# A change to a kernel

A Trainium2 kernel in Tile. Each change is traced through the code before it is run; then its result is given, and at the end why.

## The inputs

From the reference program:

~~~python
kernel_name = 'mk_conv_preact_d2_conv_nchw96_9f5660'
~~~

The reference program's inputs, by name, type and shape:

~~~text
x: float32 [4, 96, 128, 128]
L0_conv_in_w: float32 [192, 96]
L0_conv_in_b: float32 [192]
L0_conv_dw_w: float32 [192, 1, 3, 3]
L0_conv_dw_b: float32 [192]
L0_conv_x_proj_weight: float32 [4, 8, 192]
L0_conv_dt_projs_weight: float32 [4, 192, 6]
L0_conv_dt_projs_bias: float32 [4, 192]
L0_conv_A_logs: float32 [768, 1]
L0_conv_Ds: float32 [768]
L0_conv_ln_w: float32 [192]
L0_conv_ln_b: float32 [192]
L0_conv_out_w: float32 [96, 192]
L0_conv_out_b: float32 [96]
L1_conv_w_conv2: float32 [96, 96, 3, 3]
L1_conv_aw1: float32 [96, 96, 3, 3]
L1_conv_aw2: float32 [96, 96, 3, 3]
L1_conv_aw3: float32 [96, 96, 3, 3]
L1_conv_w_full: float32 [96, 192, 1, 1]
L1_conv_b_full: float32 [96]
L1_conv_sc1: float32 []
L1_conv_sc2: float32 []
L1_conv_res_coef: float32 []
L1_conv_nc1: float32 []
L1_conv_nc2: float32 []
~~~

## The kernel

This version passes the check below. Parts that the changes do not touch are left out, as marked.

~~~python
import math
from contextlib import ExitStack
import concourse.bass as bass
import concourse.tile as tile
from concourse import mybir
from concourse.masks import make_identity
from concourse._compat import with_exitstack
F32 = mybir.dt.float32
BF16 = mybir.dt.bfloat16
AF = mybir.ActivationFunctionType
ALU = mybir.AluOpType
AX = mybir.AxisListType
PSUM = bass.MemoryType.PSUM
DRAM = bass.MemoryType.DRAM
C = 96
H = W = 128
# ... lines 17 to 27 left out
TW = 4
NP = TW + 2
TN = W // TW
PB = TN + 1
PP = PB * TW
AA = 2.0
AR = 12
LR = 4
# ... lines 36 to 38 left out
NV = W // 3
# ... lines 40 to 48 left out
RS = SN // W
# ... lines 50 to 84 left out
):
    nc = tc.nc
    NB = x.shape[0]
# ... lines 88 to 90 left out
    def load(src, name):
        t = const.tile(list(src.shape), F32, name=name, tag=name)
        nc.sync.dma_start(t, src)
        return t
    def load_inner(src, name, pool=const):
        t = pool.tile([128, 2] + list(src.shape[2:]), F32, name=name, tag=name)
        for p, j, c0, c1, at in ((0, 0, 0, 96, 0), (96, 1, 0, 32, 0), (0, 1, 32, 96, 1), (64, 1, 32, 96, 1)):
# ... lines 98 to 100 left out
    with tc.tile_pool(name="wx", bufs=1) as wx:
# ... lines 102 to 108 left out
        for _, ch, g, p, n in HALVES:
# ... lines 110 to 127 left out
        at = 32 * q + 16
# ... lines 129 to 152 left out
    def combine(ps, stats, mat, name, mv=None):
# ... lines 154 to 157 left out
        p1 = bank(ps)[:n, 0:2]
        nc.tensor.matmul(p1, lhsT=mat, rhs=mv, start=True, stop=True)
        r = small.tile([n, 2], F32, name=name, tag=name)
        nc.vector.tensor_copy(r, p1)
        d2 = small.tile([n, 1], F32, name=f"d2{n}", tag=f"d2{n}")
        nc.vector.tensor_sub(d2, mv[:, 0:1], r[:, 0:1])
        nc.vector.tensor_mul(d2, d2, d2)
        p2 = bank(ps)[:n, 0:2]
# ... lines 166 to 182 left out
    def other_weights():
# ... lines 184 to 187 left out
        with (
            tc.tile_pool(name="w0", bufs=1, side="right") as w0,
            tc.tile_pool(name="ps0", bufs=1, space=PSUM, side="right") as ps0,
# ... lines 191 to 234 left out
        return ps.tile([128, CH], F32, name="bank", tag="bank")
# ... lines 236 to 253 left out
    class Later:
        def __init__(self):
            self.queue = []
        def __call__(self, f, chunks=0):
            self.queue.append((chunks, f))
        def tick(self):
            due = [f for k, f in self.queue if k == 0]
            self.queue = [(k - 1, f) for k, f in self.queue if k]
            for f in due:
                f()
        def flush(self):
            while self.queue:
                self.tick()
# ... lines 267 to 269 left out
        before = {}
# ... lines 271 to 281 left out
    def chain(*gens):
        for g in gens:
            yield from g
    def drain(gen):
        for _ in gen:
            pass
    def project_weights(pool):
        ws = []
        with tc.tile_pool(name="wq", bufs=1, side="left") as pq:
# ... lines 291 to 322 left out
            taps = dram.tile([KK + 1, H * PW], F32, name="taps", bufs=1)
# ... lines 324 to 330 left out
        stats = pool.tile([C, NCH, 6], F32, name="stats", tag="stats")
# ... lines 332 to 345 left out
    def project(b, weights, mv, beside, zb, xrows, ps):
        ws, taps = weights
        SP = ZR * PW + 2
        last = H // ZR - 1
        with tc.tile_pool(name="a2", bufs=2, side="left") as p2:
# ... lines 351 to 403 left out
                def f():
                    nc.scalar.activation(to, v, AF.Tanh)
                    later(lambda: nc.vector.scalar_tensor_tensor(
                        to, to, 1.0, v, ALU.add, ALU.mult
                    ))
                by_table.append([2, f])
            def tick(cost):
                later.tick()
                for e in by_table[:]:
                    e[0] -= 1
                    if e[0] < 0:
                        by_table.remove(e)
                        e[1]()
                return cost
# ... lines 418 to 555 left out
            drain(beside)
    def softplus(dst, src, bias):
        nc.scalar.activation(dst, src, AF.Softplus, bias=bias)
    def ssm_scan(zb, xrows, yms, ready):
        with (
            tc.tile_pool(name="b1", bufs=1, side="right") as p1,
            tc.tile_pool(name="bps", bufs=1, space=PSUM, side="right") as ps,
# ... lines 563 to 778 left out
    def ssm_output(b, yms, xnew, stats, ps, side, turned):
        with tc.tile_pool(name="c2", bufs=2, side=side) as p2:
# ... lines 781 to 792 left out
            def sums(c, j):
                sq, pm = sums_of[c]
                for g in range(4):
                    rhs = sq if g % 2 else ys[c][:, j]
                    nc.tensor.matmul(
                        pm[32 * g : 32 * g + 32],
                        lhsT=mean192[:, 0:32],
                        rhs=rhs[:, bass.ts(g // 2, CH)],
                        start=(j == 0),
                        stop=(j == 1),
                    )
                if j == 0:
                    squares(c, 1)
# ... lines 806 to 863 left out
            for c in range(NS + 2):
                new, old = c < NS, c - 2 if c >= 2 else None
                mid = c - 1 if 1 <= c <= NS else None
# ... lines 867 to 888 left out
                if old is not None:
                    scaled(old, 1, po)
                    load_y(c + 1)
                if new:
                    sums(c, 1)
                yield 1.4
                if old is not None:
                    nc.sync.dma_start(xnew[:, bass.ts(old, SN)], near.pop(old)[turned])
                yield 1.4
# ... lines 898 to 904 stand in the diff
            def piece(t):
                if t < NS:
                    y = p4.tile([C, SN], F32, name="xn")
                    nc.sync.dma_start(y, xnew[:, bass.ts(t, SN)])
                    ahead.append(y)
            for i in range(3):
                piece(i)
            gs, mv = combine(ps, stats.rearrange("p c s -> p (c s)"), gmean, "gs")
# ... lines 913 to 934 left out
            p1 = ExitStack()
            p2 = p1.enter_context(tc.tile_pool(name="n1", bufs=2, side=side))
# ... lines 937 to 952 left out
            p2 = pools.enter_context(tc.tile_pool(name="n2", bufs=2, side=side))
# ... lines 954 to 992 left out
            rs, rh, half = col("rs", 2), col("rh", 2), col("half", 2)
# ... lines 994 to 1002 left out
            for m, s in ((scale, shift), (up[:, 0:1], up[:, 1:2]), (low[:, 0:1], low[:, 1:2])):
                nc.vector.scalar_tensor_tensor(s, m, shift0, s, ALU.mult, ALU.add)
                nc.vector.tensor_scalar(m, m, a, None, ALU.mult)
            nc.vector.tensor_scalar(low[:, 0:1], low[:, 0:1], 1.0, None, ALU.add)
            thr = kept[:, 8:9]
            nc.vector.reciprocal(thr, a)
            nc.vector.scalar_tensor_tensor(thr, shift0, -1.0, thr, ALU.mult, ALU.mult)
# ... lines 1010 to 1023 stand in the diff
                piece(i + 3)
# ... lines 1025 to 1031 stand in the diff
                        )
                        k, parts = TW * R, 2
                    else:
                        h = p2.tile([C, RS * PW], F32, name=f"half{side_}")
# ... lines 1036 to 1038 left out
                        k, parts = RS, 1
# ... lines 1040 to 1078 left out
    def pair_weights():
        four, nine, taps = [], [], []
        with tc.tile_pool(name="wq", bufs=2, side="right") as pw:
# ... lines 1082 to 1093 left out
            for i, g in enumerate(taps):
                g = g.rearrange("p h w j o -> p h w (j o)")
                wt = pw.tile([C, 3, NP, 2 * C], F32, name="wt")
                s = pw.tile([C, 3, 2 * C], F32, name="s")
                products_weights(wt, g, s)
                for made, t in ((four, wt), (nine, g)):
                    wd = dram.tile(
# ... lines 1101 to 1105 left out
    def stacked_weights(pool, wd, name, eng=nc.sync):
# ... lines 1107 to 1117 left out
    PAIRS = ((0, 5), (1, 3), (2, 4))
    PAIR = {i: k for k, pair in enumerate(PAIRS) for i in pair}
    SLOT = {i: pair.index(i) for pair in PAIRS for i in pair}
    FOUR = ((1, 0), (3, 32), (2, 64), (4, 96))
    TWO = ((0, 64), (5, 96))
    def product_stack(pool, wd, name, eng=nc.sync):
        n = wd.shape[3]
        w1 = pool.tile([128, NP, n], F32, name=f"{name}1", tag=f"{name}1")
        w2 = pool.tile([128, NP, n], F32, name=f"{name}2", tag=f"{name}2")
        w3 = pool.tile([128, 2, n], F32, name=f"{name}3", tag=f"{name}3")
        eng.dma_start(w1[0:96], wd[:, 0])
        eng.dma_start(w1[96:128], wd[64:96, 1])
        for h in (1, 2):
            eng.dma_start(w2[64 * h - 64 : 64 * h], wd[0:64, h])
        for j, of in enumerate((FOUR, TWO)):
            for i, p in of:
                eng.dma_start(w3[p : p + 32, j], wd[64:96, 2, i])
        return w1, w2, w3
    def padded(t, r):
        v = t[:, : r * PP].rearrange("p (h w) -> p h w", w=PP)
        nc.gpsimd.memset(v[:, :, W + 1 : PP], 0.0)
        nc.gpsimd.memset(v[:, :, 0:1], 0.0)
        nc.gpsimd.memset(t[:, r * PP :], 0.0)
        return v[:, :, 1 : W + 1]
# ... lines 1142 to 1165 stand in the diff
                outer, v[:, :, 2 * PB : 2 * PB + 2 * TN], -a2, v[:, :, 1 : 1 + 2 * TN],
                ALU.mult, ALU.add,
# ... lines 1168 to 1178 stand in the diff
            x2 = pool.tile([p, most, 2, PB], F32, name="x2", bufs=1)[:, :r]
            nc.scalar.mul(x4, t[:, : r * PP], a2)
# ... lines 1181 to 1196 stand in the diff
        v = t[:, : r * PP].rearrange("p (h x) -> p h x", x=PP)
        def x(k):
            return v[:, :, k : k + W - TW + 1 : TW]
        def made():
            f = pool.tile([C, 6, r, TN], F32, name="diff", bufs=1)
            pl = pool.tile([C, NP, r * TN], F32, name="pl")
            stt = nc.vector.scalar_tensor_tensor
            for k in range(TW):
                stt(f[:, k], x(k), -AA * AA, x(k + 2), ALU.mult, ALU.add)
# ... lines 1206 to 1216 left out
    def store_planes(eng, m, r0, r, pl):
        to = m[:, :, r0 + 1 : r0 + 1 + r].rearrange("c i h t -> c i (h t)")
        eng.dma_start(to, pl)
    def pairs_of(ps):
        return ps.tile([128, 2, CH], F32, name="two", tag="two")
    def products(ps, jobs, ws, later, evac, threes=False, fill=()):
# ... lines 1223 to 1258 left out
        outer, sums = evac
        fill = iter(fill)
# ... lines 1261 to 1265 left out
        to = {0: a[:, 0], 5: a[:, 1]}
        for i, _ in TWO:
# ... lines 1268 to 1276 left out
        to = {1: a[:, 0], 3: a[:, 1], 2: b[:, 0], 4: b[:, 1]}
        for i, _ in FOUR:
# ... lines 1279 to 1328 left out
    class Taps:
        def __init__(self, ps, later, pool, slots, taps):
            self.ps, self.later, self.pool, self.slots = ps, later, pool, slots
            self.taps = [(k, min(k + taps, KK)) for k in range(0, KK, taps)]
            self.sm = pool.tile([C, KK, C], F32, name="sm")
            self.rings = [pool.tile([128, 3, slots, PW], F32, name=f"ring{i}") for i in range(2)]
            for t in self.rings:
                nc.gpsimd.memset(t[:, :, :, 0:1].rearrange("p r i w -> p (r i) w"), 0.0)
            self.groups, self.todo, self.rest = 0, [], ()
# ... lines 1338 to 1385 left out
        def complete(self, rows):
            while self.groups < NG and GROUP * (self.groups + 1) <= rows:
                for ks in self.taps:
                    kept = {}
                    for m in (0, 1):
                        self.todo.append(
                            lambda g=self.groups, m=m, ks=ks, kept=kept: self.turned(g, m, ks, kept)
                        )
                    self.todo.append(
                        lambda g=self.groups, ks=ks, kept=kept: self.multiplied(g == 0, ks, kept)
                    )
                self.groups += 1
        def some(self, n):
            for _ in range(n):
# ... lines 1400 to 1405 stand in the diff
                self.later.flush()
            flat = self.sm.rearrange("p t o -> p (t o)")
            sc = 1.0 / math.sqrt(C * KK)
            mx = col("mx")
            nc.vector.reduce_max(mx, flat, AX.X)
            nc.vector.tensor_scalar(mx, mx, -sc, None, ALU.mult)
            den = col("den")
            nc.scalar.activation(flat, flat, AF.Exp, scale=sc, bias=mx, accum_out=den)
# ... lines 1414 to 1420 stand in the diff
                for w in range(3):
                    nc.tensor.transpose(pT[:, w * C : (w + 1) * C], self.sm[:, 3 * h + w], ident)
                nc.vector.tensor_copy(v[:, h].rearrange("p w o -> p (w o)"), pT)
            wt = self.flat(0)[0:C, : 3 * NP * C].rearrange("p (h i o) -> p h i o", h=3, i=NP)
# ... lines 1425 to 1430 stand in the diff
        def __init__(self, ps, later, pool):
            self.ps, self.later, self.pool = ps, later, pool
            self.taps = [(0, 5), (5, KK)]
            self.sm = pool.tile([C, KK, C], F32, name="sm")
            self.rings = [
                pool.tile([128, 2, AR, PW], F32, name=f"ring{i}", tag=f"ring{i}") for i in range(2)
            ]
            for t in self.rings:
                nc.gpsimd.memset(t[:, :, :, W:PW], 0.0)
            self.todo, self.rest = [], ()
# ... lines 1441 to 1444 left out
        def both(self, s, g, ks, kept):
# ... lines 1446 to 1465 left out
        def complete(self, s, r):
            for ks in self.taps:
                groups = [{} for _ in range(r // 6)]
                for g, kept in enumerate(groups):
                    self.todo.append(
                        lambda g=g, ks=ks, kept=kept: self.both(s, g, ks, kept)
                    )
                self.todo.append(
                    lambda ks=ks, groups=groups: self.multiplied(s == 0, ks, *groups)
                )
    def last_32(img, m, v, c0, r, k):
        r0, r = r
        def f():
            if m:
                for i in range(v.shape[1]):
                    nc.vector.bn_stats(img.c2a[96:128, k + i], v[96:128, i])
                to = img.c2d[64:96, r0 * W : (r0 + r) * W]
            else:
                to = img.vd[64:96, (r0 + 1) * PW : (r0 + 1 + r) * PW]
            to = to.rearrange("c (h w) -> c h w", h=r)
            for i in range(v.shape[1]):
                nc.sync.dma_start(to[:, 3 * i : 3 * i + v.shape[2]], v[96:128, i])
        return f
    def first_64(img, m, t, parts, chunks, k):
        def f():
            if m:
                for p, e, v, _ in parts:
                    for i in range(v.shape[1]):
                        nc.vector.bn_stats(img.c2b[p:e, k + i], v[:, i])
            for q, (r0, r) in enumerate(chunks):
                if m:
                    to = img.c2d[0:64, r0 * W : (r0 + r) * W]
                else:
                    to = img.vd[0:64, (r0 + 1) * PW : (r0 + 1 + r) * PW]
                nc.sync.dma_start(to, t[64 * q : 64 * q + 64, : to.shape[1]])
        return f
    def pair_sets(img, taps, later, pool, rows, inputs, convolve, lift):
# ... lines 1503 to 1505 left out
        per = rows // 3
        for s, chunks in enumerate(strips_of(rows)):
            for m in (0, 1):
                read = []
                for q, (r0, r) in enumerate(chunks):
                    read.append(inputs(c, q))
                    c += 1
                    jobs = [(0, 128, 0, read[q], r * W)]
                    to = [(0, 128, taps.rows(m, r0, r, 1), r)]
                    v = taps.rows(m, r0, r, 1 if m else 0)
                    then = last_32(img, m, v, 0, (r0, r), per * (2 * s + q))
                    yield from convolve(jobs, m, to, then)
                    yield from taps.some(2)
                jobs = [
# ... lines 1520 to 1528 left out
                else:
                    to = [
                        (64 * i, 64 * i + 64, by_threes(v[64 * i : 64 * i + 64, :r], r), r)
                        for i, r in enumerate(rs)
                    ]
                rest = convolve(jobs, m, to, first_64(img, m, t, to, chunks, per * s))
                if m and sum(chunks[-1]) == H:
                    taps.rest = rest
                    later.flush()
                else:
                    yield from rest
                    inputs(c, 2)
# ... lines 1541 to 1720 stand in the diff
            todo = [(m, c) for s in strips_of(3) for m in (0, 1) for c in s]
            maps = (img.x1d, img.x2d)
            raw = {}
            def load(c):
                if c in raw or c >= len(todo):
                    return
                m, (r0, r) = todo[c]
# ... lines 1728 to 1741 left out
            def convolve(jobs, m, to, then):
# ... lines 1743 to 1757 left out
                def out():
                    for p, e, v, r in to:
                        of = pc[p:e, : r * W].rearrange("p (h w) -> p h w", w=W)
                        nc.scalar.copy(v, by_threes(of, r))
                    later(then)
                later(out)
            for c in range(3):
                load(c)
# ... lines 1766 to 1790 stand in the diff
        ob = out[img.b].rearrange("c h w -> c (h w)")
        with (
            tc.tile_pool(name="f1", bufs=1, side=side) as p1,
            tc.tile_pool(name="f3", bufs=2, side=side) as p3,
        ):
            so, _ = combine(ps, img.ost.rearrange("p c s -> p (c s)"), mean96, "so")
# ... lines 1797 to 1807 left out
            halves = ((mva[96:128], m96[96:128]), (mvb, mrows[img.mapped]))
# ... lines 1809 to 1872 left out
    class Image:
        def __init__(self, b):
            self.b = b
            self.xnew = dram.tile([C, L], F32, name="xnew", bufs=3)
            self.x1p, self.x2p, self.vp = planes[b % 2]
            self.x1d, self.x2d, self.vd = maps if b == 0 else (None, None, None)
# ... lines 1879 to 1885 stand in the diff
            n = NSTRIP
            self.c2a, self.c2b, self.ost = (
                istats[self.b % 2].tile([p, k, 6], F32, name=m, tag=m)
                for m, p, k in (("c2a", 128, 4 * n), ("c2b", 128, 2 * n), ("ost", C, H // 4))
            )
        def norm(self, yms, ps, side):
            yield from ssm_output(self.b, yms, self.xnew, self.stats, ps, side, self.b > 0)
# ... lines 1893 to 1902 stand in the diff
    zb, yms = (
        [dram.tile(shape, F32, name=f"{n}{p}", tag=f"{n}{p}", bufs=1) for p in range(npair)]
        for n, shape in (("zb", [2, 2 * C, NU, H, UW]), ("yms", [2, 2 * C, L]))
    )
    xrows = [
        dram.tile([2, 2, 3 * RANK + 6, L], BF16, name=f"xrows{b}", tag=f"xrows{b}", bufs=1)
        for b in range(NB)
# ... lines 1910 to 1923 left out
    psl = early.enter_context(tc.tile_pool(name="psl", bufs=3, space=PSUM, side="left"))
    last = ssm_scan(zb, xrows, yms, ready)
    with tc.tile_pool(name="wp", bufs=1, side="left") as wp:
        stats = {}
        stats[0], run = image_stats(0, wp)
        weights = project_weights(wp)
        with tc.tile_pool(name="a0", bufs=8, side="right") as p2:
            drain(run(p2, 8, nc.sync))
        first = len(traced())
        others = other_weights()
        for images, pace in (([0], 0.25), ([1], 0.75), ([2, 3], 1.35)):
            left = projections(images, weights, stats, wp, psl)
            if images[0] == 0:
                next(left)
                next(others)
                made = pair_weights()
# ... lines 1940 to 1942 left out
                maps = [new_map(n) for n in ("x1d", "x2d", "vd")]
                planes = [
                    [new_planes(f"{n}{i}") for n in ("x1p", "x2p", "vp")] for i in range(2)
                ]
                four, nine = next(made)
# ... lines 1948 to 1953 left out
            drain(left)
    istats = [ctx.enter_context(tc.tile_pool(name="istats0", bufs=1, side="left"))]
    imgs = {0: Image(0)}
    imgs[0].begin()
    left = chain(imgs[0].norm(yms[0][0], psl, "left"), imgs[0].split(psl, "left"))
    co_run(left, last, 0.5)
    drain(left)
    left = direct_maps(imgs[0], psl)
    co_run(left, last, 1.15)
    drain(last)
    in_order(first)
# ... lines 1965 to 1972 stand in the diff
    )
    co_run(left, light, 1.0)
    drain(left)
    early.close()
    const = ctx.enter_context(tc.tile_pool(name="const2", bufs=1, side="left"))
    wful = load(w_full, "wful")
    m96 = filled(1.0 / C, "m96", 128, 128)
    mrows = []
    for i, rows in enumerate((H // 2, H // 2 + 1)):
        mrows.append(const.tile([128, 128], F32, name=f"mrows{i}", tag=f"mrows{i}"))
        nc.vector.memset(mrows[i][0:64], rows / (H * C))
        nc.vector.memset(mrows[i][64:128], (H - rows) / (H * C))
# ... lines 1985 to 2008 stand in the diff
    def arr(name):
        return np.asarray(inputs[name])
    def halves(a):
        a = a.reshape(a.shape[:-1] + (2, C))
        return np.moveaxis(a, -1, 0)
    def taps(a):
# ... lines 2015 to 2019 left out
    for at, k in ((0, 0), (8, 2), (32, 1), (40, 3)):
# ... lines 2021 to 2070 left out
~~~

## The check

Each version is built for the chip and then run in the instruction-level simulator with its race detector on. The run must end, and the outputs must be finite and agree with the reference within bounds. A version can fail by a data race, a semaphore race, a deadlock, NaN or inf, wrong values, a read of memory that it has not written, or a refusal by the build. The simulator fills memory that was never written with NaN and refuses most reads of bytes that still belong to an earlier tile. Tile gives a tile its slot at its first write; tiles of one tag take their slots in the order in which the code first writes them, while other ready work may be reordered; a deadlock over slots is found when the kernel is built. The race detector takes semaphore waits and drains, with what follows from them, as order. Queue order serves between TensorE's matmuls and transposes, except in the row-tile case below; on another engine it does not order a compute instruction's write after an earlier compute instruction's read, whatever the distance. It also counts as data races, when nothing orders them, two engines on one PSUM bank and 32-partition quadrant, reads included; two matmuls from different row tiles of one tiling mode into one bank and quadrant; and two Pool instructions in which different Q7 cores both read or both write the same 16 partitions, the cores being counted from each operand's start partition. A wait on an engine's compute instruction covers its earlier compute instructions. Most reads of SBUF or PSUM bytes last written under another tensor's name are refused, padding included.

## Change 1, to the kernel above

~~~diff
--- before.py
+++ after.py
@@ -898,7 +898,7 @@
                 if new:
                     rows(c)
                 yield 1.4
-    def split_norm(xnew, x1d, x2d, stats, keep, cnt, ps, side, planes, vector):
+    def split_norm(xnew, x1d, x2d, stats, keep, cnt, ps, side, planes, vector, done):
         with ExitStack() as pools:
             p4 = pools.enter_context(tc.tile_pool(name="n4", bufs=3, side=side))
             ahead = []
@@ -1010,14 +1010,18 @@
             keep.update(up=up, low=low, thr=thr, scale=scale, shift=shift)
             def stored(i, m, h):
                 if planes:
-                    return planes_of(
-                        later, p2, h, RS, lambda pl: store_planes(nc.sync, m, i * RS, RS, pl),
-                        vector=vector(i, m is x2d),
-                    )
+                    def then(pl):
+                        store_planes(nc.sync, m, i * RS, RS, pl)
+                        done[m is x2d] = (i + 1) * RS
+                    return planes_of(later, p2, h, RS, then, vector=vector(i, m is x2d))
                 at = (i * RS + 1) * PW
                 return lambda: nc.scalar.dma_start(m[:, at : at + RS * PW], h)
-            half = [p2.tile([C, RS * PP], F32, name=f"half{j}", bufs=1) for j in range(2)] if planes else []
-            for h in half:
+            half = [
+                [p2.tile([C, RS * PP], F32, name=f"half{j}{k}", bufs=1) for k in range(2 - j)]
+                for j in range(2)
+                if planes
+            ]
+            for h in sum(half, []):
                 nc.gpsimd.memset(h.rearrange("p (a b) -> p a b", b=PB)[:, :, TN:PB], 0.0)
             for i in range(NS):
                 y = ahead.pop(0)
@@ -1025,7 +1029,7 @@
                 for side_, m in ((0, x1d), (1, x2d)):
                     op = ALU.is_le if side_ else ALU.is_gt
                     if planes:
-                        h = half[side_]
+                        h = half[side_][i % len(half[side_])]
                         v, to = (
                             t.rearrange("p (a b) -> p a b", b=b)[:, :, 0:TN]
                             for t, b in ((y, TN), (h, PB))
@@ -1142,24 +1146,21 @@
     def planes_of(later, pool, t, r, then, most=RS, vector=False, bufs=2, p=C):
         a2 = AA * AA
         v = t[:, : r * PP].rearrange("p (h x) -> p h x", x=PP)
-        def made():
-            f = pool.tile([p, most, 6 * TN + 4], F32, name="diff", bufs=1)[:, :r]
-            pl = pool.tile([p, NP, most * TN], F32, name="pl", bufs=bufs)[:, :, : r * TN]
-            at, out = 0, []
-            for n in (2 * PB, 2 * TN, 2 * PB):
-                out.append(f[:, :, at : at + n])
-                at += n
-            return out, pl
-        def sums(eng, mid, outer, pl):
+        def planes(name, bufs):
+            pl = pool.tile([p, NP, most * TN], F32, name=name, bufs=bufs)[:, :, : r * TN]
+            return pl, [pl[:, i].rearrange("p (h t) -> p h t", t=TN) for i in range(NP)]
+        def sums(eng, mid, outer, to):
             f1, f2 = mid[:, :, 0:TN], mid[:, :, PB : PB + TN]
             f3, f0 = outer[:, :, 0:TN], outer[:, :, TN:]
             for i, op, x, y in (
                 (1, eng.tensor_add, f2, f1), (2, eng.tensor_sub, f2, f1),
                 (0, eng.tensor_sub, f2, f0), (5, eng.tensor_sub, f3, f1),
             ):
-                op(pl[:, i].rearrange("p (h t) -> p h t", t=TN), x, y)
+                op(to[i], x, y)
         def at_once():
-            (mid, outer, df), pl = made()
+            f = pool.tile([p, most, 6 * TN + 4], F32, name="diff", bufs=1)[:, :r]
+            mid, outer, df = f[:, :, : 2 * PB], f[:, :, 2 * PB : 130], f[:, :, 130:]
+            pl, to = planes("plv", 1)
             stt = nc.vector.scalar_tensor_tensor
             stt(mid, v[:, :, : 2 * PB], -a2, v[:, :, 2 * PB :], ALU.mult, ALU.add)
             stt(
@@ -1168,11 +1169,8 @@
             )
             nc.vector.tensor_sub(df, v[:, :, 2 * PB :], v[:, :, : 2 * PB])
             for i, f in ((3, AA), (4, -AA)):
-                stt(
-                    pl[:, i].rearrange("p (h t) -> p h t", t=TN),
-                    df[:, :, 0:TN], f, df[:, :, PB : PB + TN], ALU.mult, ALU.add,
-                )
-            sums(nc.vector, mid, outer, pl)
+                stt(to[i], df[:, :, 0:TN], f, df[:, :, PB : PB + TN], ALU.mult, ALU.add)
+            sums(nc.vector, mid, outer, to)
             later(lambda: then(pl))
         def scaled():
             x4 = pool.tile([p, most * PP], F32, name="x4", bufs=bufs)[:, : r * PP]
@@ -1181,16 +1179,17 @@
             nc.scalar.mul(x2, v.rearrange("p h (k b) -> p h k b", b=PB)[:, :, 0:TW:2], AA)
             later(lambda: differences(x4.rearrange("p (h x) -> p h x", x=PP), x2))
         def differences(x4, x2):
-            (mid, outer, df), pl = made()
-            d1, d2 = df[:, :, 0:TN], df[:, :, PB : PB + TN]
+            mid, outer = x4[:, :, : 2 * PB], x4[:, :, 2 * PB : 2 * PB + 2 * TN]
+            d1 = x2[:, :, 0, 0:TN]
+            pl, to = planes("pl", 1)
             sub, add = nc.gpsimd.tensor_sub, nc.gpsimd.tensor_add
-            sub(mid, v[:, :, 2 * PB :], x4[:, :, : 2 * PB])
-            sub(outer, v[:, :, 1 : 1 + 2 * TN], x4[:, :, 2 * PB : 2 * PB + 2 * TN])
-            sub(d2, v[:, :, 3 * PB : 3 * PB + TN], v[:, :, PB : PB + TN])
-            sub(d1, x2[:, :, 1, 0:TN], x2[:, :, 0, 0:TN])
-            for i, op in ((3, add), (4, sub)):
-                op(pl[:, i].rearrange("p (h t) -> p h t", t=TN), d2, d1)
-            sums(nc.gpsimd, mid, outer, pl)
+            sub(mid, v[:, :, 2 * PB :], mid)
+            sub(outer, v[:, :, 1 : 1 + 2 * TN], outer)
+            sub(to[4], v[:, :, 3 * PB : 3 * PB + TN], v[:, :, PB : PB + TN])
+            sub(d1, x2[:, :, 1, 0:TN], d1)
+            add(to[3], to[4], d1)
+            sub(to[4], to[4], d1)
+            sums(nc.gpsimd, mid, outer, to)
             later(lambda: then(pl), 2)
         return at_once if vector else scaled
     def pixel_planes(later, pool, t, r, then):
@@ -1400,6 +1399,10 @@
                 if self.todo:
                     yield from self.todo.pop(0)()
         def weights(self):
+            rest = iter(self.rest)
+            self.later.flush()
+            for _ in range(3):
+                yield next(rest, 0.0)
             self.later.flush()
             while self.todo:
                 yield from self.some(1)
@@ -1414,7 +1417,8 @@
             nc.vector.reciprocal(den, den)
             nc.vector.tensor_scalar(flat, flat, den, None, ALU.mult)
             yield 4.0
-            yield from self.rest
+            for _ in range(2):
+                yield next(rest, 0.0)
             v = self.flat(1)[0:C, : KK * C].rearrange("p (h w o) -> p h w o", h=3, w=3)
             for h in range(3):
                 pT = self.part(C, 3 * C)
@@ -1425,6 +1429,7 @@
             s = self.flat(1)[0:C, KK * C : 12 * C].rearrange("p (h o) -> p h o", h=3)
             products_weights(wt, v, s)
             self.wt = wt
+            yield from rest
             self.later.flush()
             yield 4.0
     class PairTaps(Taps):
@@ -1541,180 +1546,186 @@
                     yield from taps.some(2)
             taps.complete(sum(chunks[-1]))
             yield from lift(2 * rows * s)
-    def attention(img, ps):
-        with (
-            tc.tile_pool(name="d1", bufs=1, side="left") as p1,
-            tc.tile_pool(name="d2", bufs=2, side="left") as p2,
-        ):
-            later = Later()
+    class Attention:
+        def __init__(self, ps, p1, p2):
+            self.ps, self.p1, self.p2 = ps, p1, p2
+            self.later = Later()
             chunks = strips_of(AR // 2)
-            chunks = [(c[0][0], sum(r for _, r in c)) for c in chunks]
-            todo = [(2, c) for c in chunks]
-            if not img.mapped:
-                todo = [(m, c) for c in chunks for m in (0, 1)] + todo
-            maps = (img.x1p, img.x2p, img.vp)
-            raw, cols = {}, {}
-            def load(c, k):
-                if c >= len(todo):
-                    return
-                m, (r0, r) = todo[c]
-                r = (r + 2) // 3 * 3
-                i0, i1 = PAIRS[k]
-                pair = slice(i0, i1 + 1, i1 - i0)
-                ya = p2.tile([128, 2, (AR + 2) * TN], F32, name="ya", bufs=8)
-                for p, e, c0, h, n in ((0, 96, 0, 0, 2), (96, 128, 64, 1, 1)):
-                    src = maps[m][c0 : c0 + e - p, pair, r0 + h : r0 + h + r + n]
+            self.chunks = [(c[0][0], sum(r for _, r in c)) for c in chunks]
+            self.todo = [(0, 2, c) for c in self.chunks]
+            for b in range(1, NB):
+                self.todo += [(b, m, c) for c in self.chunks for m in (0, 1)]
+                self.todo += [(b, 2, c) for c in self.chunks]
+            self.raw, self.cols, self.c = {}, {}, 0
+        def load(self, c, k):
+            if c >= len(self.todo):
+                return
+            b, m, (r0, r) = self.todo[c]
+            img = imgs[b]
+            if m < 2:
+                img.until(r0 + r + 2)
+            src_of = (img.x1p, img.x2p, img.vp)[m]
+            r = (r + 2) // 3 * 3
+            i0, i1 = PAIRS[k]
+            pair = slice(i0, i1 + 1, i1 - i0)
+            ya = self.p2.tile([128, 2, (AR + 2) * TN], F32, name="ya", bufs=8)
+            for p, e, c0, h, n in ((0, 96, 0, 0, 2), (96, 128, 64, 1, 1)):
+                src = src_of[c0 : c0 + e - p, pair, r0 + h : r0 + h + r + n]
+                nc.sync.dma_start(
+                    ya[p:e, :, : (r + n) * TN], src.rearrange("c i h t -> c i (h t)")
+                )
+            self.raw.setdefault(c, ([], []))[0].append(ya)
+            if k == 1:
+                yc = self.p2.tile([64, AR * TN], F32, name="yc")
+                for i, p in FOUR[:2]:
+                    src = src_of[64:96, i, r0 + 2 : r0 + 2 + r]
                     nc.sync.dma_start(
-                        ya[p:e, :, : (r + n) * TN], src.rearrange("c i h t -> c i (h t)")
-                    )
-                raw.setdefault(c, ([], []))[0].append(ya)
-                if k == 1:
-                    yc = p2.tile([64, AR * TN], F32, name="yc")
-                    for i, p in FOUR[:2]:
-                        src = maps[m][64:96, i, r0 + 2 : r0 + 2 + r]
-                        nc.sync.dma_start(
-                            yc[p : p + 32, : r * TN], src.rearrange("c h t -> c (h t)")
-                        )
-                    raw[c][1].append(yc)
-            def turn(c):
-                if c >= len(todo):
-                    return [None] * 6
-                n = (todo[c][1][1] + 2) // 3 * 3 * TN
-                yb = []
-                ya, yc = raw[c]
-                cols[c] = ya, yb, yc
-                def copy(h, k):
-                    if h == 1:
-                        yb.append(p2.tile([128, 2, AR * TN], F32, name="yb", bufs=4))
-                    nc.scalar.copy(
-                        yb[k][64 * h - 64 : 64 * h, :, :n], ya[k][0:64, :, h * TN : h * TN + n]
-                    )
-                return [lambda h=h, k=k: copy(h, k) for k in range(3) for h in (1, 2)]
-            def both(*fs):
-                return lambda: [f() for f in fs if f]
-            def loading(c, k):
-                return lambda: load(c, k)
+                        yc[p : p + 32, : r * TN], src.rearrange("c h t -> c (h t)")
+                    )
+                self.raw[c][1].append(yc)
+        def turn(self, c):
+            if c >= len(self.todo):
+                return [None] * 6
+            n = (self.todo[c][2][1] + 2) // 3 * 3 * TN
+            yb = []
+            ya, yc = self.raw[c]
+            self.cols[c] = ya, yb, yc
+            def copy(h, k):
+                if h == 1:
+                    yb.append(self.p2.tile([128, 2, AR * TN], F32, name="yb", bufs=4))
+                nc.scalar.copy(
+                    yb[k][64 * h - 64 : 64 * h, :, :n], ya[k][0:64, :, h * TN : h * TN + n]
+                )
+            return [lambda h=h, k=k: copy(h, k) for k in range(3) for h in (1, 2)]
+        def begin(self):
             for c in (0, 1):
                 for k in range(3):
-                    load(c, k)
-            for f in turn(0):
+                    self.load(c, k)
+            for f in self.turn(0):
                 f()
-            c = 0
-            own = p1.tile([128, AR * PP], F32, name="own")
-            if not img.mapped:
-                taps = PairTaps(ps, later, p1)
-                nc.gpsimd.memset(own, 0.0)
-                last = own[64:96, : AR * W]
-                vv = own.rearrange("p (h j b) -> p h j b", j=TW, b=PB)[:, :, :, 0:TN]
-                def value_out(r0, r):
-                    def f():
-                        hr = r // 2
-                        for i, a in enumerate((0, hr)):
-                            def then(pl, a=a):
-                                store_planes(nc.sync, img.vp[0:64], r0 + a, hr, pl[0:64])
-                                store_planes(nc.sync, img.vp[64:96], r0 + a, hr, pl[96:128])
-                            later(planes_of(
-                                later, p2, own[:, a * PP :], hr, then, AR // 2, bufs=1, p=128
-                            ), 3 * i)
-                    return f
-                for s, (r0, r) in enumerate(chunks):
+        def strip(self):
+            c = self.c
+            self.c += 1
+            fill = self.turn(c + 1)
+            self.raw.pop(c)
+            return self.cols.pop(c), fill, [lambda k=k: self.load(c + 2, k) for k in range(3)]
+    def attention(img, at):
+        ps, p1, p2, later, chunks = at.ps, at.p1, at.p2, at.later, at.chunks
+        def both(*fs):
+            return lambda: [f() for f in fs if f]
+        own = p1.tile([128, AR * PP], F32, name="own")
+        if not img.mapped:
+            taps = PairTaps(ps, later, p1)
+            nc.gpsimd.memset(own, 0.0)
+            last = own[64:96, : AR * W]
+            vv = own.rearrange("p (h j b) -> p h j b", j=TW, b=PB)[:, :, :, 0:TN]
+            def value_out(r0, r):
+                def f():
                     hr = r // 2
-                    for m in (0, 1):
-                        fill = turn(c + 1)
-                        t = cols.pop(c)
-                        raw.pop(c)
-                        r3 = (r + 2) // 3 * 3
-                        to = taps.rings[m][:, s % 2, :r3]
-                        def first_out(m=m, r0=r0, r=r, r3=r3, to=to):
-                            v = to[96:128, :, 0:W].rearrange("p (q i) (t j) -> p q i j t", q=3, j=TW)
-                            if m:
-                                x = to[96:128, :, 0:W]
-                                for q in range(0, r, 4):
-                                    k = min(4, r - q)
-                                    nc.vector.bn_stats(img.c2a[96:128, 3 * (r0 // AR) + q // 4], x[:, q : q + k])
-                                d = last.rearrange("p (h j t) -> p h j t", j=TW, t=TN)
-                            else:
-                                d = vv[96:128]
-                            for q in range(3):
-                                nc.gpsimd.tensor_copy(d[:, q:r3:3], v[:, q])
-                            if m:
+                    for i, a in enumerate((0, hr)):
+                        def then(pl, a=a):
+                            store_planes(nc.sync, img.vp[0:64], r0 + a, hr, pl[0:64])
+                            store_planes(nc.sync, img.vp[64:96], r0 + a, hr, pl[96:128])
+                        later(planes_of(
+                            later, p2, own[:, a * PP :], hr, then, AR // 2, bufs=1, p=128
+                        ), 3 * i)
+                return f
+            for s, (r0, r) in enumerate(chunks):
+                hr = r // 2
+                for m in (0, 1):
+                    t, fill, load = at.strip()
+                    r3 = (r + 2) // 3 * 3
+                    to = taps.rings[m][:, s % 2, :r3]
+                    def first_out(m=m, r0=r0, r=r, r3=r3, to=to):
+                        v = to[96:128, :, 0:W].rearrange("p (q i) (t j) -> p q i j t", q=3, j=TW)
+                        if m:
+                            x = to[96:128, :, 0:W]
+                            for q in range(0, r, 4):
+                                k = min(4, r - q)
+                                nc.vector.bn_stats(img.c2a[96:128, 3 * (r0 // AR) + q // 4], x[:, q : q + k])
+                            d = last.rearrange("p (h j t) -> p h j t", j=TW, t=TN)
+                        else:
+                            d = vv[96:128]
+                        for q in range(3):
+                            nc.gpsimd.tensor_copy(d[:, q:r3:3], v[:, q])
+                        if m:
+                            nc.sync.dma_start(
+                                img.c2d[64:96, r0 * W : (r0 + r) * W], last[:, : r * W]
+                            )
+                    evac = outputs(
+                        p2, 128, r3 * TN, [(0, 128, to[:, :, 0:W])], later, first_out
+                    )
+                    yield from products(
+                        ps, [(0, 128, 0, t, 0, r3)], pairs[m], later, evac, True,
+                        [
+                            both(fill[0], load[0]), fill[1], None, load[1]
+                        ],
+                    )
+                    yield from taps.some(1 if m else 2)
+                    jobs = [(64 * q, 64 * q + 64, 128, t, q * hr, hr) for q in range(2)]
+                    if m:
+                        oc = p2.tile([128, AR // 2 * W], F32, name="oc", bufs=1)
+                        to = [(0, 128, oc[:, : hr * W].rearrange("p (h j t) -> p h j t", j=TW, t=TN))]
+                        def then(oc=oc, s=s, r0=r0, hr=hr):
+                            per = 3 if hr % 4 else 4
+                            for i in range(hr // per):
+                                nc.vector.bn_stats(
+                                    img.c2b[:, 2 * s + i], oc[:, i * per * W : (i + 1) * per * W]
+                                )
+                            for q in range(2):
+                                at = (r0 + q * hr) * W
                                 nc.sync.dma_start(
-                                    img.c2d[64:96, r0 * W : (r0 + r) * W], last[:, : r * W]
+                                    img.c2d[0:64, at : at + hr * W],
+                                    oc[64 * q : 64 * q + 64, : hr * W],
                                 )
-                        evac = outputs(
-                            p2, 128, r3 * TN, [(0, 128, to[:, :, 0:W])], later, first_out
-                        )
-                        yield from products(
-                            ps, [(0, 128, 0, t, 0, r3)], pairs[m], later, evac, True,
-                            [
-                                both(fill[0], loading(c + 2, 0)), fill[1], None, loading(c + 2, 1)
-                            ],
-                        )
+                    else:
+                        to = [
+                            (64 * q, 64 * q + 64, vv[0:64, q * hr : (q + 1) * hr])
+                            for q in range(2)
+                        ]
+                        then = value_out(r0, r)
+                    evac = outputs(p2, 128, hr * TN, to, later, then)
+                    rest = products(ps, jobs, pairs[m], later, evac, fill=[
+                        None, None, both(fill[2], load[2]), *fill[3:]
+                    ])
+                    if m and r0 + r == H:
+                        taps.rest = rest
+                    else:
+                        yield from rest
                         yield from taps.some(1 if m else 2)
-                        jobs = [(64 * q, 64 * q + 64, 128, t, q * hr, hr) for q in range(2)]
-                        if m:
-                            oc = p2.tile([128, AR // 2 * W], F32, name="oc", bufs=1)
-                            to = [(0, 128, oc[:, : hr * W].rearrange("p (h j t) -> p h j t", j=TW, t=TN))]
-                            def then(oc=oc, s=s, r0=r0, hr=hr):
-                                per = 3 if hr % 4 else 4
-                                for i in range(hr // per):
-                                    nc.vector.bn_stats(
-                                        img.c2b[:, 2 * s + i], oc[:, i * per * W : (i + 1) * per * W]
-                                    )
-                                for q in range(2):
-                                    at = (r0 + q * hr) * W
-                                    nc.sync.dma_start(
-                                        img.c2d[0:64, at : at + hr * W],
-                                        oc[64 * q : 64 * q + 64, : hr * W],
-                                    )
-                        else:
-                            to = [
-                                (64 * q, 64 * q + 64, vv[0:64, q * hr : (q + 1) * hr])
-                                for q in range(2)
-                            ]
-                            then = value_out(r0, r)
-                        evac = outputs(p2, 128, hr * TN, to, later, then)
-                        yield from products(ps, jobs, pairs[m], later, evac, fill=[
-                            None, None, both(fill[2], loading(c + 2, 2)), *fill[3:]
-                        ])
-                        c += 1
-                        yield from taps.some(1 if m else 2)
-                    taps.complete(s, min(r, 3 * NV - r0))
-                yield from taps.weights()
-                ws = product_stack(p1, taps.wt, "wa", nc.scalar)
+                taps.complete(s, min(r, 3 * NV - r0))
+            yield from taps.weights()
+            ws = product_stack(p1, taps.wt, "wa", nc.scalar)
+        else:
+            ws = product_stack(p1, img.watd, "wa", nc.scalar)
+        yield 3.0
+        for i, (r0, r) in enumerate(chunks):
+            t, fill, load = at.strip()
+            oc = own[0:C, : AR * W]
+            def out(oc=oc, r0=r0, r=r):
+                for a in range(0, r, 4):
+                    nc.vector.bn_stats(
+                        img.ost[:, (r0 + a) // 4], oc[:, a * W : (a + 4) * W]
+                    )
+                nc.sync.dma_start(img.od[:, r0 * W : (r0 + r) * W], oc[:, : r * W])
+            v = oc[:, : r * W]
+            if img.mapped:
+                v = v.rearrange("p (h w) -> p h w", w=W)
             else:
-                ws = product_stack(p1, img.watd, "wa", nc.scalar)
-            yield 3.0
-            for i, (r0, r) in enumerate(chunks):
-                fill = turn(c + 1)
-                t = cols.pop(c)
-                raw.pop(c)
-                oc = own[0:C, : AR * W]
-                def out(oc=oc, r0=r0, r=r):
-                    for a in range(0, r, 4):
-                        nc.vector.bn_stats(
-                            img.ost[:, (r0 + a) // 4], oc[:, a * W : (a + 4) * W]
-                        )
-                    nc.sync.dma_start(img.od[:, r0 * W : (r0 + r) * W], oc[:, : r * W])
-                v = oc[:, : r * W]
-                if img.mapped:
-                    v = v.rearrange("p (h w) -> p h w", w=W)
-                else:
-                    v = v.rearrange("p (h j t) -> p h j t", j=TW, t=TN)
-                to = [(0, C, v)]
-                evac = outputs(p2, C, r * TN, to, later, out)
-                yield from products(ps, [(0, C, 0, t, 0, r)], ws, later, evac, fill=[
-                    both(fill[0], loading(c + 2, 0)), fill[1], both(fill[2], loading(c + 2, 1)),
-                    fill[3], both(fill[4], loading(c + 2, 2)), fill[5],
-                ])
-                c += 1
-            later.flush()
+                v = v.rearrange("p (h j t) -> p h j t", j=TW, t=TN)
+            to = [(0, C, v)]
+            evac = outputs(p2, C, r * TN, to, later, out)
+            yield from products(ps, [(0, C, 0, t, 0, r)], ws, later, evac, fill=[
+                both(fill[0], load[0]), fill[1], both(fill[2], load[1]),
+                fill[3], both(fill[4], load[2]), fill[5],
+            ])
     def direct_maps(img, ps):
         img.mapped = True
         with (
             tc.tile_pool(name="g1", bufs=1, side="left") as p1,
             tc.tile_pool(name="g2", bufs=2, side="left") as p2,
             tc.tile_pool(name="g3", bufs=3, side="left") as p3,
+            ExitStack() as pools,
         ):
             later = Later()
             ws = [stacked_weights(p1, wd, f"wn{i}") for i, wd in enumerate(nine)]
@@ -1766,25 +1777,30 @@
             taps = Taps(ps, later, p1, 6, 3)
             yield 3.0
             lifted = [0]
+            lifts = []
             def lift(rows):
                 for _ in range(4 if rows < H else H // LR):
                     a = lifted[0]
-                    if img.lifts is None or a + LR > rows:
+                    if not img.lifting or a + LR > rows:
                         return
+                    if not lifts:
+                        lifts.append(
+                            pools.enter_context(tc.tile_pool(name="lifts", bufs=2, side="left"))
+                        )
                     lifted[0] = a + LR
-                    h = img.lifts.tile([C, LR * PP + 4], F32, name="lift")
+                    h = lifts[0].tile([C, LR * PP + 4], F32, name="lift")
                     to = padded(h, LR)
                     src = img.vd[:, (a + 1) * PW : (a + LR + 1) * PW]
                     src = src.rearrange("c (h w) -> c h w", w=PW)
                     nc.sync.dma_start(to, src[:, :, 1:PW])
                     later(pixel_planes(
-                        later, img.lifts, h, LR, lambda pl, a=a: store_planes(nc.sync, img.vp, a, LR, pl)
+                        later, lifts[0], h, LR, lambda pl, a=a: store_planes(nc.sync, img.vp, a, LR, pl)
                     ), 2)
                     yield 1.2
             yield from pair_sets(img, taps, later, p2, 3, inputs, convolve, lift)
-            yield from lift(H)
             yield from taps.weights()
             nc.scalar.dma_start(img.watd, taps.wt)
+            yield from lift(H)
     def attn_output(img, ps, side):
         keep = img.keep
         up, low, thr, scale, shift = (keep[n] for n in ("up", "low", "thr", "scale", "shift"))
@@ -1879,7 +1895,8 @@
             self.stats = istats[b % 2].tile([C, NCH, 6], F32, name="xstats", tag="xstats")
             self.cnt = istats[b % 2].tile([C, 5, NS], F32, name="cnt", tag="cnt")
             self.keep = {}
-            self.mapped, self.lifts = False, None
+            self.mapped, self.lifting = False, False
+            self.done = [0, 0]
             self.watd = None if b else dram.tile([C, 3, NP, C], F32, name="watd", bufs=1)
         def begin(self):
             self.c2d, self.od = (dram.tile([C, L], F32, name=n) for n in ("c2d", "od"))
@@ -1893,10 +1910,14 @@
         def split(self, ps, side, vector=lambda i, second: False):
             halves = (self.x1p, self.x2p) if self.b else (self.x1d, self.x2d)
             yield from split_norm(
-                self.xnew, *halves, self.stats, self.keep, self.cnt, ps, side, self.b > 0, vector
+                self.xnew, *halves, self.stats, self.keep, self.cnt, ps, side, self.b > 0, vector,
+                self.done,
             )
-        def attend(self, ps):
-            yield from attention(self, ps)
+        def until(self, rows):
+            while min(self.done) < min(rows, H):
+                assert next(light, 0) != 0
+        def attend(self, at):
+            yield from attention(self, at)
         def close(self, ps, side):
             yield from attn_output(self, ps, side)
     npair = NB // 2
@@ -1965,8 +1986,7 @@
     istats.append(ctx.enter_context(tc.tile_pool(name="istats1", bufs=1, side="right")))
     psr = ctx.enter_context(tc.tile_pool(name="psr", bufs=2, space=PSUM, side="right"))
     imgs[1] = Image(1)
-    lifting = ExitStack()
-    imgs[0].lifts = lifting.enter_context(tc.tile_pool(name="lifts", bufs=2, side="right"))
+    imgs[0].lifting = True
     light = chain(
         imgs[1].norm(yms[0][1], psr, "right"),
         imgs[1].split(psr, "right", lambda i, second: second),
@@ -1985,24 +2005,30 @@
     psl = ctx.enter_context(tc.tile_pool(name="psa", bufs=3, space=PSUM, side="left"))
     wp = ctx.enter_context(tc.tile_pool(name="wpairs", bufs=1, side="left"))
     pairs = []
+    at = Attention(
+        psl,
+        ctx.enter_context(tc.tile_pool(name="d1", bufs=1, side="left")),
+        ctx.enter_context(tc.tile_pool(name="d2", bufs=2, side="left")),
+    )
+    at.begin()
+    pairs.extend(product_stack(wp, wd, f"wd{i}") for i, wd in enumerate(four))
     for b in range(NB):
         after = []
         if b:
+            if b > 1:
+                drain(light)
             imgs[b].begin()
             if b + 1 < NB:
                 imgs[b + 1] = Image(b + 1)
                 after.append(imgs[b + 1].norm(yms[(b + 1) // 2][(b + 1) % 2], psr, "right"))
                 after.append(imgs[b + 1].split(psr, "right", lambda i, second: second))
             after.append(imgs[b - 1].close(psr, "right"))
-        light = chain(*([] if b else [light]), *after)
-        left = imgs[b].attend(psl)
-        if not pairs:
-            next(left)
-            pairs.extend(product_stack(wp, wd, f"wd{i}") for i, wd in enumerate(four))
+        light = chain(light, *after)
+        left = imgs[b].attend(at)
         co_run(left, light, 1.0 if b else 1.5)
         drain(left)
-        drain(light)
-        lifting.close()
+    at.later.flush()
+    drain(light)
     drain(imgs[NB - 1].close(psr, "right"))
 def _laid_out(inputs):
     import numpy as np
~~~

### Trace

1. Hunks in order.
- `split_norm` gains `done`. `stored` gains a `then` that sets `done[m is x2d]`.
- `half` becomes lists: `half00`, `half01`, `half10`.
- `planes_of`: tag "diff" only in `at_once`; planes in "plv" or "pl", both bufs=1; `differences` works in place in x4, x2 and `to[4]`.
- `weights`: splits `self.rest` into three parts (3 yields, 2 yields, remainder).
- `attention`: class `Attention` with one `todo` list and one `Later` across images; `until` pulls `light`.
- `direct_maps`: pool "lifts" is opened inside `lift`, on the left side; `lift(H)` moves after `taps.weights()`.
- Image fields and the driver loop: `drain(light)` moves; d1 and d2 are opened once.

2. `half`. For j=0, `range(2 - j)` gives two tiles; for j=1, one. `h = half[side_][i % len(half[side_])]`: i=0 gives half00, i=1 half01, i=2 half00; side 1 always half10. The memset runs over `sum(half, [])`, so all three get their pad column. Without planes the outer list is empty and the branch is not entered. The bool index in `done[m is x2d]` is legal Python. This closes at the memset line.

3. `differences` in place. PB=33, PP=132, TN=32. `mid` is x4 0..65 and `outer` is x4 66..129, disjoint. `sub(mid, v[:, :, 2 * PB :], mid)` is elementwise on identical addresses and has the old operand order. `d1` overwrites x2 slot 0 with slot 1 minus slot 0. `to[4]` holds d2; `add(to[3], to[4], d1)` reads it before `sub(to[4], to[4], d1)` replaces it. The sums then use f1=mid[0:32], f2=mid[33:65], f3=outer[0:32], f0=outer[32:64]. Values equal the old ones. All operands are SBUF, legal on GpSimd.

4. `at_once`: width 6·32+4=196; mid 0..65, outer 66..129, df 130..195. The widths 66, 64, 66 match the old loop's slices. The loop name `f` shadows the tile only after the slices exist.

5. Does "pl" with bufs=1 block in `value_out`? Take T as the tick that runs it: entry A has delay 0, entry B delay 3. T+1: A scales. T+2: A's differences, then its store is queued with 2. T+4: B scales. T+5: the queue holds A's store before B's differences, and `due` keeps that order. So the store precedes the next first write. That call already used bufs=1 for "pl". In `split_norm` the depth falls from two to one; its ticks are in lines left out, but the store sits on the sync queue and needs only its own planes, so no cycle appears in the printed lines.

6. `Attention.todo`. Image 0 lists only (0, 2, chunk); image b lists (b, 0), (b, 1) per chunk, then (b, 2). `strip` advances `c` once per `products` pair in the map phase, and once per chunk in the output phase, as the old code did. `begin` loads c=0 and 1, both m=2, so `until` is not called before `light` exists in its loop form. Later, `until(r0 + r + 2)` pulls `light` until both `done` entries cover the halo row; row counts stop at H through `min(rows, H)`. At b=1 the chain puts image 2's norm and split ahead of close(0), so the pull reaches the split. For b=2, `drain(light)` precedes `begin`. The assertion fails only on a zero yield or exhaustion; the visible light yields are 1.4, the others are left out.

7. `weights` with a deferred `rest`. In `attention`, only the last m=1 second product is deferred. Its fill holds the remaining `copy` calls and `load[2]`, and `yield from rest` finishes them before the output phase takes `cols`. The rings hold the first product's output, flushed by the first `later.flush()`. The PSUM tiles that `products` holds at a pause are in lines left out; nothing printed exceeds the pool.

8. The "lifts" pool: entered in `pools`, the last item of the `with`, so it closes before g3, g2, g1. The stack order on the left holds.

9. Now the moved `lift(H)`. Its body reads `later(pixel_planes(...), 2)`, followed by `yield 1.2`. It contains no tick. The planes are computed and stored only when `later` is ticked three times for the entry, plus once more if the inner call queues its store. Who ticks after the move? The end of the generator is now
`yield from taps.weights()`, `nc.scalar.dma_start(img.watd, taps.wt)`, `yield from lift(H)`, and the next line is `def attn_output`. The old order had `lift(H)` first, then `weights`, whose `self.later.flush()` emptied the queue. The new last flush is inside `weights`, before `lift(H)`.

10. Does `lift(H)` have work left? Within the strips the call is `lift(2 * rows * s)` with rows=3. H=128 gives 43 three-row chunks, paired into 22 strips, so s ends at 21: the bound is 126. `if not img.lifting or a + LR > rows: return` with LR=4: a=120 passes (124), a=124 gives 128 > 126 and returns. So at best `lifted[0]` is 124 before the last call. `lift(H)` then takes a=124: the tile `h` is allocated, padded and loaded, and the entry is queued with delay 2. On the next resume a=128, 132 > 128, return. The generator ends with the entry in the queue. `later` is a local of `direct_maps`; `at.later` is a different `Later()`, so `at.later.flush()` cannot run it, and `co_run` and `drain` only step generators.

11. Consequence: `store_planes(nc.sync, img.vp, 124, LR, pl)` never happens, so rows 125..128 of image 0's `vp` (index r0+1) keep what they had. Who else writes them? `value_out` runs only when `not img.mapped`, and image 0 is mapped. `planes[0]` is shared with image 2, whose writes come later. `new_planes` is left out; rows that hold data need no initial value for the passing code, and only the border would.

12. The reader: `Attention.load` with b=0, m=2, last chunk ending at 128 reads `r0 + h : r0 + h + r + n`, which covers rows 125..128. They go through `ya` and `yc` into matmuls and to `img.od` and `img.ost`. DRAM that was never written is NaN in the simulator. Were `new_planes` to fill whole planes with zeros, the result would be finite and wrong instead.

13. Weighing: the lost flush is met on every schedule, while the slot and PSUM questions rest on unseen lines. Forecast: the build ends, and NaN from the unwritten last four value rows of image 0 reaches its output. A refusal of the unwritten read itself is the next likeliest form, then wrong values.

Verdict before the run: it produces NaN or inf (chance of passing: 5 in 100).

### Result

The version produced NaN or inf.

~~~text
NonfiniteError: vp0_762 has 6144 nan elements, 7.142857142857142%
~~~

## Trying a fix

Steps 9 to 11 found the fault: the entries that `lift(H)` queues are never run. The message fits image 0's value planes: 86016 elements are 96 * 2 * 14 * 32, a 14-row load by `Attention.load`, and 6144 are one row. With chunks at multiples of 12, likely from `strips_of`, the gap starts at row 12k + 13, so likely more than step 10's one lift is lost. A repair must empty `direct_maps`'s own `later` after `lift(H)` and inside its pools. Moving the call back would undo the new order. The shared queue has a related gap: for the last image `light` starts with `close` of the image before, whose `combine` reads `img.ost`, while that image's last `out` can still be queued. It needs a flush before that chain.

~~~diff
--- before.py
+++ after.py
@@ -1802,4 +1802,5 @@
             nc.scalar.dma_start(img.watd, taps.wt)
             yield from lift(H)
+            later.flush()
     def attn_output(img, ps, side):
         keep = img.keep
@@ -2024,4 +2025,6 @@
                 after.append(imgs[b + 1].split(psr, "right", lambda i, second: second))
             after.append(imgs[b - 1].close(psr, "right"))
+        if b + 1 == NB:
+            at.later.flush()
         light = chain(light, *after)
         left = imgs[b].attend(at)
~~~

The flush traces every queued `pixel_planes` and its store before `at.begin()` reads `vp`, so all value rows are written. Several lifts queued over two slots need the scheduler to place their reads between later loads, as the order before the change did. The second flush only traces pending output sooner. Hidden risks remain: PSUM tiles held by the deferred `rest`, SBUF room for "lifts" on the left, and work carried from one image to the next over `own`. Chance of passing: 66 in 100.

The patched version passed the check.

The run confirms that emptying `direct_maps`'s own `later` after `lift(H)` cures the fault (not run on a chip), and the change's order is kept. The chunk starts were inferred from the left-out `strips_of`. The flush before the last chain was not tested alone: whether it was needed is not shown. It gives up carrying queued work from the image before into the last one. No further place to mend shows in the printed lines.

## Why change 1 failed

A queued closure runs only when its own queue is ticked; this comes from the code of `Later`, where `__call__` only appends. Before the change, `self.later.flush()` inside `taps.weights()` came after `lift(H)` and emptied the same queue, so the last `store_planes(nc.sync, img.vp, a, LR, pl)` were issued. A chip would also read whatever those DRAM rows held (not run).

The trace in hindsight. The forecast was right, and steps 9 and 11 decided it.

Step 10's "`lift(H)` then takes a=124" does not fit the message if chunks start at multiples of `AR`: one bad row in a 14-row load then points to an earlier `a`. The step took it that the lifts had reached its bound of 126. That bound rests on `strips_of`, whose lines are left out. `imgs[0].lifting` is also set only after `drain(last)`, and one call within the strips lifts at most four groups.

On the same reading, step 11's "rows 125..128" is too few, and step 12's "last chunk ending at 128" is not the load that the message names. Step 13 expected the NaN at image 0's output, but the message names the plane `vp0` itself, with the element count of a load.

The result settles step 12's doubt: `new_planes` did not fill those rows. The trace named `img.ost` but did not ask whether it is complete when `close` reads it, while the shared queue may still hold work for it; no run showed a failure there.

To carry over. When a call that only queues work is moved past the last flush of its queue, check that something still ticks that queue until it is empty before the generator ends and its local `Later` is lost.
